# A change to a kernel

A Trainium2 kernel in Tile for eight cores. Each change is traced through the code before it is run; then its result is given, and at the end why.

## The inputs

From the reference program:

~~~python
kernel_name = 'mk_cond_seq_d1_seqx_r4_0dc797'
~~~

The reference program's inputs, by name, type and shape, before any split over the cores:

~~~text
x: bfloat16 [32, 64, 288]
cond_1152: bfloat16 [32, 288]
L0_cond_w_adaln: bfloat16 [288, 1728]
L0_cond_b_adaln: bfloat16 [1728]
L0_cond_w_qkv: bfloat16 [288, 864]
L0_cond_b_qkv: bfloat16 [864]
L0_cond_w_proj: bfloat16 [288, 288]
L0_cond_b_proj: bfloat16 [288]
L0_cond_w_gate: bfloat16 [288, 4]
L0_cond_w1: bfloat16 [4, 288, 1152]
L0_cond_b1: bfloat16 [4, 1152]
L0_cond_w2: bfloat16 [4, 1152, 288]
L0_cond_b2: bfloat16 [4, 288]
~~~

## The kernel

This version passes the check below.

~~~python
import concourse.bass as bass
import concourse.tile as tile
from concourse import mybir
from concourse.kernels.custom_comms.operand import get_peer_info
from concourse.libnrt import ArmIdentity
from concourse.masks import make_identity
F32 = mybir.dt.float32
BF16 = mybir.dt.bfloat16
ALU = mybir.AluOpType
ACTF = mybir.ActivationFunctionType
AX = mybir.AxisListType
ENG = mybir.EngineType
C = 288
KC = 96
NH = 16
HD = 18
NE = 4
H = 1152
NCH = H // 128
EPS = 1e-6
def input_shard_spec():
    return {
        "x": (("core_a", "core_b", "hbm"), None, None),
        "cond_1152": (("core_a", "core_b", "hbm"), None),
    }
def free_ap(ap, dims):
    return bass.AP(ap.tensor, ap.offset, [list(ap.ap[0])] + [list(d) for d in dims])
def rows(k):
    return KC + 1 if k == 2 else KC
def kernel(tc: tile.TileContext, ins: dict, outs: list) -> None:
    nc = tc.nc
    x_d, cond_d = ins["x"], ins["cond_1152"]
    wa_d, ba_d = ins["L0_cond_w_adaln"], ins["L0_cond_b_adaln"]
    wq_d, bq_d = ins["L0_cond_w_qkv"], ins["L0_cond_b_qkv"]
    wp_d, bp_d = ins["L0_cond_w_proj"], ins["L0_cond_b_proj"]
    wg_d = ins["L0_cond_w_gate"]
    w1_d, b1_d = ins["L0_cond_w1"], ins["L0_cond_b1"]
    w2_d, b2_d = ins["L0_cond_w2"], ins["L0_cond_b2"]
    out = outs[0]
    groups = [list(range(8))]
    TT = range(2)
    def split(ap):
        return ap.rearrange("(k p) n -> p k n", p=KC)
    with (
        tc.sbuf_pool(name="const", bufs=1) as cp,
        tc.sbuf_pool(name="work", bufs=2) as wk,
        tc.sbuf_pool(name="hid", bufs=3) as hp,
        tc.psum_pool(name="psA", bufs=3) as psA,
        tc.psum_pool(name="psS", bufs=1) as psS,
        tc.psum_pool(name="psW", bufs=1) as psW,
    ):
        cond = cp.tile([4, C], BF16, name="cond")
        nc.scalar.dma_start(out=cond[:], in_=cond_d[:, :])
        x_sb = cp.tile([128, 2, C], BF16, name="x_sb")
        nc.sync.dma_start(
            out=x_sb[:],
            in_=x_d.rearrange("b n c -> (b n) c").rearrange("(t p) c -> p t c", p=128),
        )
        wa = cp.tile([KC + 1, 3, 6 * C], BF16, name="wa")
        wq = cp.tile([KC + 1, 3, 3 * C], BF16, name="wq")
        wp = cp.tile([KC + 1, 3, C], BF16, name="wp")
        wg = cp.tile([128, 3, NE], BF16, name="wg")
        b2 = cp.tile([128, C], BF16, name="b2")
        b1q = cp.tile([128, 2, 2, 128], BF16, name="b1q")
        b1s = cp.tile([128, 128], BF16, name="b1s")
        ones = cp.tile([128, 128], BF16, name="ones")
        nc.vector.memset(ones[:], 1.0)
        b1r = cp.tile([NE * NCH, 128], BF16, name="b1r")
        w1 = [cp.tile([128, 2, H], BF16, name=f"w1_{e}") for e in range(NE)]
        w1r = cp.tile([128, NE, 2, 128], BF16, name="w1r")
        w1s = cp.tile([128, 128], BF16, name="w1s")
        w2 = [cp.tile([128, NCH, C], BF16, name=f"w2_{e}") for e in range(NE)]
        nc.scalar.dma_start(out=wa[KC : KC + 1, 2, :], in_=ba_d[:].unsqueeze(0))
        nc.sync.dma_start(out=wa[0:KC, :, 0 : 2 * C], in_=split(wa_d[:, 0 : 2 * C]))
        nc.sync.dma_start(out=wq[0:KC], in_=split(wq_d[:, :]))
        nc.sync.dma_start(out=wq[KC : KC + 1, 2, :], in_=bq_d[:].unsqueeze(0))
        nc.sync.dma_start(out=wa[0:KC, :, 2 * C : 6 * C], in_=split(wa_d[:, 2 * C : 6 * C]))
        nc.sync.dma_start(out=wp[0:KC], in_=split(wp_d[:, :]))
        nc.sync.dma_start(out=wp[KC : KC + 1, 2, :], in_=bp_d[:].unsqueeze(0))
        warm = cp.tile([128, 128], BF16, name="warm")
        nc.vector.memset(warm[:], 0.0)
        ident = cp.tile([128, 128], BF16, name="ident")
        make_identity(nc, ident[:])
        nhalf = cp.tile([128, 1], F32, name="nhalf")
        nc.gpsimd.memset(nhalf[:], -0.5)
        hT = cp.tile([KC + 1, 3, 256], BF16, name="hT")
        oT = cp.tile([KC + 1, 3, 256], BF16, name="oT")
        nT = cp.tile([128, 3, 256], BF16, name="nT")
        sT = cp.tile([KC + 1, 3, 4], BF16, name="sT")
        for z in (sT, hT, oT):
            nc.vector.memset(z[KC : KC + 1, 2, :], 1.0)
        vaug = cp.tile([128, 4, NH, HD + 1], BF16, name="vaug")
        nc.gpsimd.memset(vaug[:, :, :, HD : HD + 1], 1.0)
        nc.vector.memset(wg[:], 0.0)
        nc.vector.memset(b2[:], 0.0)
        cwp = [cp.tile([128, 128], BF16, name=f"cwp{t}") for t in TT]
        l8 = [cp.tile([128, 8], F32, name=f"l8_{t}") for t in TT]
        for t in TT:
            nc.vector.memset(cwp[t][:], 0.0)
            nc.vector.memset(l8[t][:], -3e38)
        def load_w1(e):
            nc.sync.dma_start(out=w1[e][:], in_=w1_d[e, 0:256, :].rearrange("(k p) n -> p k n", p=128))
        def load_w2(e):
            nc.sync.dma_start(out=w2[e][:], in_=w2_d[e].rearrange("(k p) n -> p k n", p=128))
        def load_w1r(i):
            for jj in range(2):
                c0 = jj * 512 + i * 128
                nc.sync.dma_start(
                    out=w1r[32 * i : 32 * i + 32, :, jj, :],
                    in_=w1_d[:, 256:288, c0 : c0 + 128].rearrange("e r c -> r e c"),
                )
        load_w1(0)
        load_w1r(0)
        load_w1(1)
        load_w1r(1)
        load_w1r(2)
        load_w2(0)
        load_w1r(3)
        nc.sync.dma_start(out=b1s[0:97:32], in_=b1_d[:, 1024:1152])
        for f in range(NE):
            nc.sync.dma_start(out=w1s[32 * f : 32 * f + 32, :], in_=w1_d[f, 256:288, 1024:1152])
        for e in range(2):
            nc.sync.dma_start(out=b1q[0:97:32, e], in_=b1_d[e, 0:1024].rearrange("(jj i c) -> i jj c", jj=2, i=4))
        load_w1(2)
        nc.sync.dma_start(out=wg[:, 0:2, :], in_=wg_d[0:256, :].rearrange("(k p) n -> p k n", p=128))
        nc.sync.dma_start(out=wg[0:32, 2, :], in_=wg_d[256:288, :])
        load_w2(1)
        nc.sync.dma_start(out=b2[0:NE, :], in_=b2_d[:, :])
        load_w2(2)
        nc.sync.dma_start(out=b1r[:], in_=b1_d.rearrange("e (j c) -> (e j) c", c=128))
        load_w1(3)
        load_w2(3)
        pieces = [(0, 0, C), (1, 0, 160), (1, 160, C)]
        every = [cp.tile([128, 8, C], BF16, name=f"every{t}") for t in TT]
        res = [cp.tile([128, b - a], BF16, name=f"res{i}") for i, (t, a, b) in enumerate(pieces)]
        def bank(shape, dtype, name, tag="big"):
            return {"b": psA, "w": psW}.get(tag[0], psS).tile(shape, dtype, name=name, tag=tag)
        def keep_warm(n, tag="w"):
            wps = bank([128, 128], F32, "wps", tag)
            for _ in range(n):
                nc.tensor.matmul(wps[:], lhsT=warm[:], rhs=warm[:], start=True, stop=True)
        def mod_cols(name, P, wcol, tag="w"):
            ps = bank([P, 2, 3, 4], F32, name, tag)
            for q in range(2):
                for cc in range(3):
                    for k in range(3):
                        nc.tensor.matmul(
                            ps[:, q, cc, :],
                            lhsT=wcol(q, cc, k),
                            rhs=sT[0 : rows(k), k, :],
                            start=(k == 0),
                            stop=(k == 2),
                        )
            sh = cp.tile([P, 3, 4], F32, name=name + "_sh")
            sc = cp.tile([P, 3, 4], F32, name=name + "_sc")
            nc.vector.tensor_scalar(sc[:], ps[:, 1], 1.0, None, op0=ALU.add)
            nc.vector.tensor_copy(sh[:], ps[:, 0])
            return sh, sc
        def layernorm_stats(src, tag, between=None):
            return layernorm_end(layernorm_begin(src, tag), tag, between)
        def layernorm_begin(src, tag):
            st = wk.tile([128, 6], F32, name="st_" + tag, tag="st_" + tag)
            nc.vector.bn_stats(st[:], src)
            return st
        def layernorm_end(st, tag, between=None):
            mv = wk.tile([128, 2], F32, name="mv_" + tag, tag="mv_" + tag)
            nc.vector.bn_aggr(mv[:], st[:])
            if between is not None:
                between()
            ve = wk.tile([128, 1], F32, name="ve_" + tag, tag="ve_" + tag)
            nc.vector.tensor_scalar(ve[:], mv[:, 1:2], EPS, None, op0=ALU.add)
            rs = wk.tile([128, 1], F32, name="rs_" + tag, tag="rs_" + tag)
            nc.gpsimd.tensor_tensor(rs[:], ve[:], nhalf[:], op=ALU.pow)
            return mv, rs
        def layernorm_apply(src, stats, tag):
            mv, rs = stats
            xh = wk.tile([128, C], BF16, name="xh_" + tag, tag="xh_" + tag)
            nc.vector.tensor_scalar(xh[:], src, mv[:, 0:1], rs[:], op0=ALU.subtract, op1=ALU.mult)
            return xh
        def transposed(src, kc=KC, tag="big"):
            ps = bank([kc, 3, 128], BF16, "tp", tag)
            for k in range(3):
                nc.tensor.transpose(ps[:, k, :], src[:, k * kc : (k + 1) * kc], ident[:])
            return ps
        def transposed2(src, kc, tags):
            wide = kc == 128
            pa = bank([kc, 2, 128], BF16, "tpa", tags[0])
            pb = bank([kc, 2 if wide else 1, 128], F32 if wide else BF16, "tpb", tags[1])
            if wide:
                for r in range(4):
                    nc.tensor.matmul(
                        pb[32 * r : 32 * r + 32, 0], lhsT=src[:, 256:C], rhs=ident[:], start=True, stop=True,
                        skip_group_check=True, tile_position=(0, 32 * r),
                    )
            else:
                nc.tensor.transpose(pb[:, 0], src[:, 2 * kc : C], ident[:])
            for k in range(2):
                nc.tensor.transpose(pa[:, k], src[:, k * kc : (k + 1) * kc], ident[:])
            if wide:
                nc.tensor.matmul(
                    pb[:, 1], lhsT=src[:, kc : 2 * kc], rhs=ident[:], start=True, stop=True, skip_group_check=True
                )
            return pa, pb
        def modulate(ps, t, dst, sh, sc):
            kc = sh.shape[0]
            pa, pb = ps
            for k, b in ((2, 0), (2, 1), (0, 0), (0, 1), (1, 0), (1, 1)):
                o = dst[0:kc, k, t * 128 + b * 64 : t * 128 + b * 64 + 64]
                half = slice(b * 64, b * 64 + 64)
                c, h = sc[:, k, 2 * t + b : 2 * t + b + 1], sh[:, k, 2 * t + b : 2 * t + b + 1]
                if k == 2 or (kc == 128 and (k, b) == (1, 1)):
                    nc.scalar.activation(o, pb[:, 2 - k, half], ACTF.Identity, scale=c, bias=h)
                else:
                    nc.vector.tensor_scalar(o, pa[:, k, half], c, h, op0=ALU.mult, op1=ALU.add)
        x1 = [cp.tile([128, C], F32, name=f"x1_{t}") for t in TT]
        gm = [cp.tile([128, 2, C], F32, name=f"gm{t}") for t in TT]
        cols = [slice(t * 128, (t + 1) * 128) for t in TT]
        wqp = cp.tile([KC + 1, 3, 2 * NH * 32], BF16, name="wqp")
        def repack(k, part, copy):
            copy(
                wqp[0 : rows(k), k, part * 512 : part * 512 + 512].rearrange("p (h d) -> p h d", d=32),
                free_ap(wq[0 : rows(k), k, part * C : part * C + 1], [[HD, NH], [1, 32]]),
            )
        srep = cp.tile([KC + 1, 3, 4, 64], BF16, name="srep")
        wam = cp.tile([KC + 1, 3, 2, 4, 32], BF16, name="wam")
        b1c = cp.tile([128, NE * NCH], F32, name="b1c")
        qk = {}
        gps_ = []
        vps, sps_, P, pps, PT, ops_, oS, n2, pj_, tg_ = {}, {}, {}, {}, {}, {}, {}, {}, {}, {}
        def project_qk(t, part, copies, tags=("big",)):
            dst = wk.tile([128, 4, 128], BF16, name=f"qk{part}", tag=f"qk{part}")
            n = 4 // len(tags)
            for h, tag in enumerate(tags):
                ps = bank([128, n, 128], F32, "qk", tag)
                for g in range(n):
                    c0 = part * 512 + (h * n + g) * 128
                    for k in range(3):
                        nc.tensor.matmul(
                            ps[:, g, :],
                            lhsT=wqp[0 : rows(k), k, c0 : c0 + 128],
                            rhs=hT[0 : rows(k), k, cols[t]],
                            start=(k == 0),
                            stop=(k == 2),
                        )
                if copies is not None:
                    copies[h](dst[:, h * n : h * n + n], ps[:])
            qk[t, part] = dst
            return dst, ps
        class project_parts:
            def __init__(self, t, part):
                self.t, self.part, self.g = t, part, 0
                self.dst = wk.tile([128, 4, 128], BF16, name=f"qk{part}", tag=f"qk{part}")
                self.ps = bank([128, 4, 128], F32, "qk")
                qk[t, part] = self.dst
            def step(self):
                g, self.g = self.g, self.g + 1
                c0 = self.part * 512 + g * 128
                for k in range(3):
                    nc.tensor.matmul(
                        self.ps[:, g, :],
                        lhsT=wqp[0 : rows(k), k, c0 : c0 + 128],
                        rhs=hT[0 : rows(k), k, cols[self.t]],
                        start=(k == 0),
                        stop=(k == 2),
                    )
            def copy(self, eng):
                eng(self.dst[:], self.ps[:])
        negm = {}
        def scores(t):
            P[t] = wk.tile([128, 4, 4, 64], BF16, name="P", tag="P")
            negm[t] = wk.tile([128, 4, 4], BF16, name="negm", tag="negm")
            sps_[t] = [bank([128, 4, 64], F32, f"s{i}", f"s{i}") for i in range(4)]
            for g in range(4):
                for i in range(4):
                    for bb in range(2):
                        nc.tensor.matmul(
                            sps_[t][i][64 * bb : 64 * bb + 64, g, :],
                            lhsT=qk[t, 0][32 * i : 32 * i + HD, g, 64 * bb : 64 * bb + 64],
                            rhs=qk[t, 1][32 * i : 32 * i + HD, g, 64 * bb : 64 * bb + 64],
                            start=(g == 0),
                            stop=False,
                            skip_group_check=True,
                            tile_position=(32 * i, 64 * bb),
                        )
        def row_max(t, i):
            nc.vector.tensor_reduce(negm[t][:, i, :], sps_[t][i][:], axis=AX.X, op=ALU.max, negate=True)
        def subtract(t, i):
            nc.tensor.matmul(
                sps_[t][i][:],
                lhsT=ident[:],
                rhs=negm[t][:, i, :].unsqueeze(2).broadcast_to([128, 4, 64]),
                start=False,
                stop=True,
                skip_group_check=True,
            )
        def expo(t, i):
            nc.scalar.activation(P[t][:, i], sps_[t][i][:], ACTF.Exp, scale=float(HD) ** -0.5)
        def values(b):
            ps = bank([128, NH, HD], F32, "vps", {2: "w", 3: "s1"}.get(b, "big"))
            for k in range(3):
                for dup in range(2):
                    nc.tensor.matmul(
                        ps[64 * dup : 64 * dup + 64].rearrange("p h d -> p (h d)"),
                        lhsT=hT[0 : rows(k), k, b * 64 : b * 64 + 64],
                        rhs=wq[0 : rows(k), k, 2 * C : 3 * C],
                        start=(k == 0),
                        stop=(k == 2),
                        tile_position=(0, 64 * dup),
                    )
            vps[b] = ps
        def values_copy(b, copy):
            copy(vaug[:, b, :, 0:HD], vps[b][:])
        def wcol2(q, cc, k):
            if cc < 2:
                c0 = (3 + q) * C + cc * 128
                return wa[0 : rows(k), k, c0 : c0 + 128]
            return wam[0 : rows(k), k, q].rearrange("p r c -> p (r c)")
        def gate_mod(t, q, tag, copy=None):
            j = (2, 5)[q]
            ps = bank([128, C], F32, "gps", tag)
            for k in range(3):
                nc.tensor.matmul(
                    ps[:],
                    lhsT=srep[0 : rows(k), k, 2 * t : 2 * t + 2].rearrange("p b n -> p (b n)"),
                    rhs=wa[0 : rows(k), k, j * C : (j + 1) * C],
                    start=(k == 0),
                    stop=(k == 2),
                )
            if copy is None:
                gps_.append(ps)
            else:
                copy(gm[t][:, q], ps[:])
        def preload_gelu():
            d = wk.tile([1, 1], F32, name="d")
            nc.scalar.activation(d[:], warm[0:1, 0:1], ACTF.Gelu_apprx_tanh)
        for t in TT:
            PT[t] = wk.tile([128, 8, 128], BF16, name="PT", tag="PT")
        def flip(t, half):
            ps = bank([128, 4, 128], BF16, "pps", "s0" if (t, half) == (0, 1) else "big")
            pps[t, half] = ps
            for u in range(4):
                i, gp = 2 * half + u // 2, u % 2
                nc.tensor.transpose(
                    ps[:, u, :], P[t][:, i, 2 * gp : 2 * gp + 2, :].rearrange("p g k -> p (g k)"), ident[:]
                )
        def flip_copy(t, half, copy):
            copy(PT[t][:, 4 * half : 4 * half + 4], pps[t, half][:])
        def mix(t, half):
            if half == 0:
                ops_[t] = [
                    bank([128, 8, HD + 1], F32, f"ops{h2}", ("big", "s2", "s3")[t * (1 + h2)]) for h2 in range(2)
                ]
            ops = ops_[t]
            for j in range(4 * half, 4 * half + 4):
                i, gp = j // 2, j % 2
                for h2 in range(2):
                    for bb in range(2):
                        nc.tensor.matmul(
                            ops[h2][64 * bb : 64 * bb + 64, j, :],
                            lhsT=PT[t][64 * h2 : 64 * h2 + 64, j, 64 * bb : 64 * bb + 64],
                            rhs=vaug[64 * h2 : 64 * h2 + 64, 2 * t + bb, 8 * gp + 4 * h2 + i, :],
                            start=True,
                            stop=True,
                            skip_group_check=True,
                            tile_position=(64 * h2, 64 * bb),
                        )
        def normalise(t):
            normalise_a(t)
            normalise_b(t)
        rc = {}
        def normalise_a(t):
            rc[t] = wk.tile([128, 2, 8, 1], F32, name="r", tag="r")
            for h2 in range(2):
                nc.vector.reciprocal(rc[t][:, h2], ops_[t][h2][:, :, HD : HD + 1])
        def normalise_b(t):
            r = rc[t]
            o_sb = wk.tile([128, NH, HD], BF16, name="o_sb", tag="o_sb")
            oS[t] = o_sb
            o_v = o_sb[:].rearrange("p (gp h2 i) d -> p h2 i gp d", gp=2, h2=2, i=4)
            ops = ops_[t]
            for h2 in range(2):
                nc.vector.tensor_tensor(
                    o_v[:, h2],
                    ops[h2][:, :, 0:HD].rearrange("p (i gp) d -> p i gp d", gp=2),
                    r[:, h2].rearrange("p (i gp) d -> p i gp d", gp=2).broadcast_to([128, 4, 2, HD]),
                    op=ALU.mult,
                )
        def turn(t):
            ps = transposed(oS[t][:].rearrange("p h d -> p (h d)"), KC, ("big", "w")[t])
            nc.scalar.copy(oT[0:KC, :, cols[t]], ps[:])
        def project(t):
            pj = bank([128, C], F32, "pj", "big")
            for k in range(3):
                nc.tensor.matmul(
                    pj[:],
                    lhsT=oT[0 : rows(k), k, cols[t]],
                    rhs=wp[0 : rows(k), k, :],
                    start=(k == 0),
                    stop=(k == 2),
                )
            pj_[t] = pj
        def residual(t):
            t2 = wk.tile([128, C], F32, name="t2", tag="t1")
            nc.vector.tensor_tensor(t2[:], pj_[t][:], gm[t][:, 0], op=ALU.mult)
            nc.vector.tensor_tensor(x1[t][:], t2[:], x_sb[:, t, :], op=ALU.add)
        cwT = [wk.tile([128, 128], BF16, name=f"cwT{t}", tag=f"cwT{t}") for t in TT]
        def logits(t):
            lg = bank([128, NE], F32, "lg")
            for k in range(3):
                nc.tensor.matmul(lg[:], lhsT=nT[:, k, cols[t]], rhs=wg[:, k, :], start=(k == 0), stop=(k == 2))
            nc.vector.tensor_copy(l8[t][:, 0:NE], lg[:])
        def gates(t):
            l = l8[t]
            m8 = wk.tile([128, 8], F32, name="m8", tag="m8")
            nc.vector.max(m8[:], l[:])
            nm = wk.tile([128, 1], F32, name="nm", tag="nm")
            nc.vector.tensor_scalar(nm[:], m8[:, 0:1], m8[:, 1:2], -0.5, op0=ALU.add, op1=ALU.mult)
            tg = wk.tile([128, NE], F32, name="tg", tag="tg")
            nc.scalar.activation(tg[:], l[:, 0:NE], ACTF.Tanh, bias=nm[:])
            tg_[t] = m8, tg
        cw = [cp.tile([128, NE], F32, name=f"cw{t}") for t in TT]
        def weights(t):
            l = l8[t]
            m8, tg = tg_[t]
            nc.vector.tensor_scalar(tg[:], tg[:], 0.5, 0.5, op0=ALU.mult, op1=ALU.add)
            nc.vector.scalar_tensor_tensor(
                cw[t][:], l[:, 0:NE], m8[:, 1:2], tg[:], op0=ALU.is_ge, op1=ALU.mult
            )
            nc.vector.tensor_copy(cwp[t][:, 0:NE], cw[t][:])
        def weights_turn(t):
            cps = bank([128, 128], BF16, "cps")
            nc.tensor.transpose(cps[:], cwp[t][:], ident[:])
            nc.vector.tensor_copy(cwT[t][:], cps[:])
        def bias_cols():
            ps = bank([128, NE * NCH], BF16, "b1ps")
            nc.tensor.transpose(ps[:], b1r[:], ident[0 : NE * NCH, 0 : NE * NCH])
            nc.vector.tensor_copy(b1c[:], ps[:])
        with tc.manual_schedule(engines={ENG.PE, ENG.DVE, ENG.Activation, ENG.Pool}):
            V, A = nc.vector.tensor_copy, nc.scalar.copy
            keep_warm(32)
            th = wk.tile([4, C], F32, name="th")
            nc.scalar.activation(th[:], cond[:], ACTF.Tanh, scale=0.5)
            sl = wk.tile([4, C], BF16, name="sl")
            st1 = [layernorm_stats(x_sb[:, 0, :], "a0")]
            nc.vector.scalar_tensor_tensor(sl[:], th[:], 1.0, cond[:], op0=ALU.add, op1=ALU.mult)
            slps = psA.tile([KC, 3, 4], BF16, name="slps", tag="big")
            for k in range(3):
                nc.tensor.transpose(slps[:, k, :], sl[:, k * KC : (k + 1) * KC], ident[0:4, 0:4])
            def halve():
                nc.vector.tensor_scalar(sT[0:KC], slps[:], 0.5, None, op0=ALU.mult)
            st1.append(layernorm_stats(x_sb[:, 1, :], "a1", halve))
            keep_warm(4)
            repack(0, 0, A)
            xh1 = [layernorm_apply(x_sb[:, t, :], st1[t], f"a{t}") for t in TT]
            for part in range(2):
                repack(2, part, nc.gpsimd.tensor_copy)
            repack(1, 0, V)
            nc.gpsimd.tensor_copy(srep[0:KC], sT[0:KC].unsqueeze(3).broadcast_to([KC, 3, 4, 64]))
            nc.gpsimd.memset(srep[KC : KC + 1, 2], 1.0)
            for k in range(3):
                nc.gpsimd.tensor_copy(
                    wam[0 : rows(k), k],
                    free_ap(wa[0 : rows(k), k, 3 * C + 256 : 3 * C + 257], [[C, 2], [0, 4], [1, 32]]),
                )
            sh1, sc1 = mod_cols(
                "m1", KC, lambda q, cc, k: wa[0 : rows(k), k, q * C + cc * KC : q * C + (cc + 1) * KC], "big"
            )
            tp = [transposed2(xh1[t], KC, (f"s{2 * t}", f"s{2 * t + 1}")) for t in TT]
            modulate(tp[0], 0, hT, sh1, sc1)
            repack(1, 1, V)
            repack(0, 1, A)
            modulate(tp[1], 1, hT, sh1, sc1)
            keep_warm(17)
            project_qk(0, 0, (A,))
            project_qk(0, 1, (A, V), ("s0", "s1"))
            values(0)
            values_copy(0, A)
            scores(0)
            values(1)
            for i in range(4):
                row_max(0, i)
            values_copy(1, A)
            q1 = project_parts(1, 0)
            q1.step()
            subtract(0, 0)
            expo(0, 0)
            q1.step()
            subtract(0, 1)
            expo(0, 1)
            q1.step()
            subtract(0, 2)
            expo(0, 2)
            subtract(0, 3)
            expo(0, 3)
            flip(0, 0)
            flip_copy(0, 0, V)
            q1.step()
            k1 = project_parts(1, 1)
            k1.step()
            flip(0, 1)
            flip_copy(0, 1, V)
            q1.copy(A)
            k1.step()
            k1.step()
            k1.step()
            k1.copy(A)
            mix(0, 0)
            mix(0, 1)
            values(2)
            scores(1)
            normalise(0)
            values_copy(2, A)
            turn(0)
            for i in range(4):
                row_max(1, i)
            gate_mod(0, 0, "w")
            subtract(1, 0)
            expo(1, 0)
            A(gm[0][:, 0], gps_.pop()[:])
            project(0)
            for i in range(1, 4):
                subtract(1, i)
                expo(1, i)
            residual(0)
            gate_mod(1, 1, "w", A)
            flip(1, 0)
            flip_copy(1, 0, A)
            flip(1, 1)
            flip_copy(1, 1, A)
            values(3)
            preload_gelu()
            st2 = {0: layernorm_stats(x1[0][:], "b0")}
            values_copy(3, V)
            n2[0] = layernorm_apply(x1[0][:], st2[0], "b0")
            sh2, sc2 = mod_cols("m2", 128, wcol2)
            mix(1, 0)
            mix(1, 1)
            tp2 = transposed2(n2[0], 128, ("big", "big"))
            gate_mod(1, 0, "big")
            normalise(1)
            modulate(tp2, 0, nT, sh2, sc2)
            turn(1)
            keep_warm(4, "s0")
            A(gm[1][:, 0], gps_.pop()[:])
        with tc.collective(replica_groups=groups, shared_outs=[e[:] for e in every], sems=3) as cc:
            plan = {(t, e): (e, 128 * t, 128 * t + 128) for t in TT for e in range(2)}
            plan[2] = (2, 0, 256)
            plan[3] = (3, 0, 256)
            chunks = [(j, j % 4, j // 4) for j in range(8)] + [(8, 4, 0)]
            def hidden(group, hooks={}):
                e, c0, c1 = group
                n = c1 - c0
                early = n == 128
                nslots = (2, 2, 2, 2, 1)
                banks = [bank([128, nslots[i], n], F32, f"hps{i}", f"s{i}" if i < 4 else "w") for i in range(5)]
                for bias in (True, False)[0 if early else 1 :]:
                    for j, i, s_ in chunks:
                        r = 32 * (e if j == 8 else i)
                        if bias:
                            lhsT = b1s[r : r + 1] if j == 8 else b1q[r : r + 1, e, s_, :]
                            rhs = ones[r : r + 1, :]
                        else:
                            lhsT = w1s[r : r + 32, :] if j == 8 else w1r[r : r + 32, e, s_, :]
                            rhs = nT[r : r + 32, 2, c0:c1]
                        nc.tensor.matmul(
                            banks[i][:, s_, :], lhsT=lhsT, rhs=rhs, start=(s_ == 0 and bias == early), stop=False,
                            skip_group_check=True, tile_position=(r, 0),
                        )
                hs = [hp.tile([128, nslots[i], n], BF16, name=f"hs{i}", tag=f"hs{i}") for i in range(5)]
                if -1 in hooks:
                    hooks[-1]()
                for b_ in range(5):
                    mine = [u for u in chunks if u[1] == b_]
                    for j, i, s_ in mine:
                        for k in range(2):
                            nc.tensor.matmul(
                                banks[i][:, s_, :], lhsT=w1[e][:, k, j * 128 : (j + 1) * 128], rhs=nT[:, k, c0:c1],
                                start=False, stop=(k == 1), skip_group_check=True,
                            )
                    if early:
                        nc.scalar.activation(hs[b_][:], banks[b_][:], ACTF.Gelu_apprx_tanh)
                    for j, i, s_ in mine if not early else ():
                        g = e * NCH + j
                        nc.scalar.activation(
                            hs[i][:, s_, :], banks[i][:, s_, :], ACTF.Gelu_apprx_tanh, bias=b1c[:, g : g + 1]
                        )
                    if b_ in hooks:
                        hooks[b_]()
                return hs
            order = sorted(chunks, key=lambda u: (u[1], u[2]))
            acc = {}
            def expert_out(t, group, hs, a, b, part):
                e, c0, c1 = group
                o0 = 128 * t - c0
                if (t, e, a) not in acc:
                    acc[t, e, a] = bank([128, b - a], F32, f"acc{t}_{e}_{a}")
                for u in order[part]:
                    j, i, s_ = u
                    nc.tensor.matmul(
                        acc[t, e, a][:], lhsT=hs[i][:, s_, o0 : o0 + 128], rhs=w2[e][:, j, a:b],
                        start=(u == order[0]), stop=(u == order[-1]),
                    )
            run = [cp.tile([128, C], F32, name=f"run{t}") for t in TT]
            base = [cp.tile([128, C], F32, name=f"base{t}") for t in TT]
            gw = [cp.tile([128, 2, C], F32, name=f"gw{t}") for t in TT]
            def add_expert(t, e):
                ps = acc[t, e, 0]
                if e == 0:
                    nc.vector.tensor_scalar(run[t][:], ps[:], cw[t][:, 0:1], None, op0=ALU.mult)
                elif e == 1:
                    nc.vector.scalar_tensor_tensor(
                        run[t][:], ps[:], cw[t][:, 1:2], run[t][:], op0=ALU.mult, op1=ALU.add
                    )
                else:
                    tmp = wk.tile([128, C], F32, name="tmp2", tag="tmp2")
                    nc.vector.tensor_tensor(tmp[:], ps[:], gw[t][:, 0], op=ALU.mult)
                    nc.vector.tensor_tensor(base[t][:], base[t][:], tmp[:], op=ALU.add)
            def add_bias(t):
                ps = bank([128, C], F32, "c2")
                nc.tensor.matmul(ps[:], lhsT=cwT[t][:], rhs=b2[:], start=True, stop=True)
                nc.vector.tensor_tensor(run[t][:], run[t][:], ps[:], op=ALU.add)
            def make_base(t):
                nc.vector.tensor_tensor(base[t][:], run[t][:], gm[t][:, 1], op=ALU.mult)
                for i in range(2):
                    nc.vector.tensor_scalar(gw[t][:, i], gm[t][:, 1], cw[t][:, 2 + i : 3 + i], None, op0=ALU.mult)
                nc.vector.tensor_tensor(base[t][:], base[t][:], x1[t][:], op=ALU.add)
            def finish(p):
                t, a, b = pieces[p]
                tmp = wk.tile([128, b - a], F32, name="tmp", tag="tmp")
                nc.vector.tensor_tensor(tmp[:], acc[t, 3, a][:], gw[t][:, 1, a:b], op=ALU.mult)
                nc.vector.tensor_tensor(res[p][:], tmp[:], base[t][:, a:b], op=ALU.add)
            arms = {int(a.logical): a for a in (ArmIdentity(k, n=128) for k in range(128))}
            out_v = out.rearrange("b n c -> (b n) c").rearrange("(r t p) c -> p r t c", r=8, t=2)
            def send(n):
                t, a, b = pieces[n]
                for arm in tc.SwitchCoreId([ENG.Pool, ENG.SP], n=128):
                    rank = arm.logical % 8
                    root = arms[arm.logical - rank]
                    if rank != 0:
                        peer = get_peer_info(arm.pa, root.pa)
                        cc.remote_dma(
                            every[t][:, rank, a:b],
                            res[n][:],
                            remote_sem=cc.sems[n],
                            pid=peer.peer_pid,
                            routing_id=peer.peer_routing_id,
                            dma_engine_mask=peer.peer_dma_mask,
                        )
                    else:
                        total = 0
                        for r in range(1, 8):
                            src = arms[arm.logical + r]
                            total += bin(get_peer_info(src.pa, arm.pa).peer_dma_mask).count("1")
                        if n == 0:
                            cc.wait_entry_barrier(synchronizes=[e[:] for e in every])
                        nc.sync.dma_start(out=out_v[:, 0, t, a:b], in_=res[n][:])
                        for m in {0: (0,), 1: (), 2: (1, 2)}[n]:
                            cc.wait_inc(cc.sems[m], total, acquire=[every[t][:]])
                        if n != 1:
                            nc.sync.dma_start(out=out_v[:, 1:8, t, :], in_=every[t][:, 1:8, :])
            V = nc.vector.tensor_copy
            with tc.manual_schedule(engines={ENG.PE, ENG.DVE, ENG.Activation}):
                tp2 = [None]
                def flip_second():
                    tp2[0] = transposed2(n2[1], 128, ("big", "big"))
                hs = {}
                def first(key, hooks={}):
                    hs[key] = hidden(plan[key], hooks)
                def second(t, key, part=slice(None), a=0, b=C):
                    expert_out(t, plan[key], hs[key], a, b, part)
                logits(0)
                first((0, 0))
                gates(0)
                project(1)
                residual(1)
                weights(0)
                gate_mod(0, 1, "big", A)
                second(0, (0, 0))
                bn1 = layernorm_begin(x1[1][:], "b1")
                mv1, rs1 = layernorm_end(bn1, "b1")
                add_expert(0, 0)
                n2[1] = layernorm_apply(x1[1][:], (mv1, rs1), "b1")
                first((0, 1))
                flip_second()
                modulate(tp2[0], 1, nT, sh2, sc2)
                second(0, (0, 1), slice(0, 6))
                logits(1)
                first((1, 0))
                gates(1)
                second(0, (0, 1), slice(6, 9))
                weights(1)
                add_expert(0, 1)
                weights_turn(0)
                first((1, 1))
                add_bias(0)
                make_base(0)
                second(1, (1, 0))
                add_expert(1, 0)
                bias_cols()
                weights_turn(1)
                first(2)
                add_bias(1)
                second(1, (1, 1))
                add_expert(1, 1)
                make_base(1)
                first(3)
                second(0, 2)
                add_expert(0, 2)
                second(0, 3)
                finish(0)
                send(0)
                second(1, 2)
                add_expert(1, 2)
                for p in (1, 2):
                    second(1, 3, a=pieces[p][1], b=pieces[p][2])
                    finish(p)
                    send(p)
~~~

## The check

Each version is built for the chip and then run in the instruction-level simulator with its race detector on. The run must end, and the outputs must be finite and agree with the reference within bounds. A version can fail by a data race, a semaphore race, a deadlock, NaN or inf, wrong values, a read of memory that it has not written, or a refusal by the build. The simulator fills memory that was never written with NaN and refuses most reads of bytes that still belong to an earlier tile. Tile gives a tile its slot at its first write; tiles of one tag take their slots in the order in which the code first writes them, while other ready work may be reordered; a deadlock over slots is found when the kernel is built.

## Change 1, to the kernel above

~~~diff
--- before.py
+++ after.py
@@ -116,7 +116,7 @@
         load_w1r(2)
         load_w2(0)
         load_w1r(3)
-        nc.sync.dma_start(out=b1s[0:97:32], in_=b1_d[:, 1024:1152])
+        nc.sync.dma_start(out=b1s[32:65:32], in_=b1_d[0:2, 1024:1152])
         for f in range(NE):
             nc.sync.dma_start(out=w1s[32 * f : 32 * f + 32, :], in_=w1_d[f, 256:288, 1024:1152])
         for e in range(2):
@@ -515,8 +515,8 @@
                 row_max(1, i)
             gate_mod(0, 0, "w")
             subtract(1, 0)
+            A(gm[0][:, 0], gps_.pop()[:])
             expo(1, 0)
-            A(gm[0][:, 0], gps_.pop()[:])
             project(0)
             for i in range(1, 4):
                 subtract(1, i)
@@ -535,13 +535,15 @@
             sh2, sc2 = mod_cols("m2", 128, wcol2)
             mix(1, 0)
             mix(1, 1)
+            gate_mod(1, 0, "s0")
             tp2 = transposed2(n2[0], 128, ("big", "big"))
-            gate_mod(1, 0, "big")
             normalise(1)
             modulate(tp2, 0, nT, sh2, sc2)
+            gate_mod(0, 1, "big")
             turn(1)
-            keep_warm(4, "s0")
-            A(gm[1][:, 0], gps_.pop()[:])
+            keep_warm(4, "s1")
+            V(gm[1][:, 0], gps_[0][:])
+            A(gm[0][:, 1], gps_[1][:])
         with tc.collective(replica_groups=groups, shared_outs=[e[:] for e in every], sems=3) as cc:
             plan = {(t, e): (e, 128 * t, 128 * t + 128) for t in TT for e in range(2)}
             plan[2] = (2, 0, 256)
@@ -555,7 +557,7 @@
                 banks = [bank([128, nslots[i], n], F32, f"hps{i}", f"s{i}" if i < 4 else "w") for i in range(5)]
                 for bias in (True, False)[0 if early else 1 :]:
                     for j, i, s_ in chunks:
-                        r = 32 * (e if j == 8 else i)
+                        r = 32 * (e + bias if j == 8 else i)
                         if bias:
                             lhsT = b1s[r : r + 1] if j == 8 else b1q[r : r + 1, e, s_, :]
                             rhs = ones[r : r + 1, :]
@@ -673,11 +675,10 @@
                 gates(0)
                 project(1)
                 residual(1)
-                weights(0)
-                gate_mod(0, 1, "big", A)
                 second(0, (0, 0))
                 bn1 = layernorm_begin(x1[1][:], "b1")
                 mv1, rs1 = layernorm_end(bn1, "b1")
+                weights(0)
                 add_expert(0, 0)
                 n2[1] = layernorm_apply(x1[1][:], (mv1, rs1), "b1")
                 first((0, 1))
~~~

### Trace

1. The hunks in order.
- H1: the `b1s` load goes from partitions 0, 32, 64, 96 (four bias rows) to partitions 32 and 64 (`b1_d[0:2, 1024:1152]`).
- H2: on ScalarE, the copy of `gm[0][:, 0]` moves in front of `expo(1, 0)`.
- H3: `gate_mod(1, 0)` moves before `tp2` and from tag "big" to "s0". `gate_mod(0, 1, "big")` is added after `modulate`. `keep_warm` moves to "s1". Two copies now index `gps_[0]` and `gps_[1]`.
- H4: in `hidden`, `r = 32 * (e + bias if j == 8 else i)`.
- H5: `weights(0)` moves behind `layernorm_end`, and the later `gate_mod(0, 1, "big", A)` goes.

2. H1 and H4, values. Does each bias matmul still meet its own row? The expression parses as `(e + bias) if j == 8 else i`. For e=0 with bias True, j=8 gives r=32, and partition 32 holds `b1_d[0, 1024:1152]`. For e=1, r=64 holds row 1. With bias False, r=0 and r=32, matching `w1s[32 * f : 32 * f + 32, :]`. For e=2 and e=3, `early` is false, so only bias False runs and r=64 or 96. Slice `32:65:32` names two partitions against a two-row source. `ones` is set on all 128 partitions. Partitions 0 and 96 of `b1s` are unwritten and never read. Values and operands agree.

3. H4, row tiles. What changes is `tile_position=(r, 0)`. `banks[4]` has tag "w", one slot of `psW`, shape [128, 1, 128] in one bank. Its first writer, for e=0, is the bias matmul at (32, 0) with K=1, `start=True`. Its second is the `w1s` matmul at (0, 0) with K=32, `start=False`. For e=1 the positions are (64, 0) and (32, 0). Both writers cover all 128 output partitions, so they share bank and quadrants. Before the change both had r=32*e, one row tile. Chunks 0 to 7 still keep one row tile per bank, since j=0 and j=4 use bank s0 and row 0, j=1 and j=5 use s1 and row 32, and so on.

4. Is anything placed between those two writers? The PE order for (0, 0) is bias j=0..8, then weights j=0..8. After bias j=8 on row group 32 come weights j=0 (row 0), 1 (32), 2 (64), 3 (96), 4 (0), 5 (32), 6 (64), 7 (96), then j=8 on row 0. No semaphore wait among them covers the bias j=8 matmul: both writers are TensorE instructions, and no read of bank "w" by another engine falls between. Only queue order remains.

5. Is queue order enough? The Trainium skill's PSUM page says that different row tiles may not access one bank at the same time, that the ISA does not restrict this, and that software must synchronise them; two such TensorE writes raise the collision error or give wrong sums. Its TensorE page says that matmuls in distinct row groups run concurrently, about 4 ns apart in start, with starts and ends in program order.

6. The counter-argument: j=1 and j=5 occupy row group 32 between the two, so bias j=8 would have streamed before j=1 starts there, and weights j=8 starts later than j=5. For e=1 the same part is played by j=2 and j=6 on row 64. That makes real overlap on the chip improbable. It is a distance of a few matmuls, though, not a wait: the later j=8 matmul, on row 0, has no ordering edge of its own with the earlier one on row 32. Tile inserts only queue order for two TensorE accesses, and queue order does not cover row tiles. Whether the detector credits the chain through a third matmul is not printed. The hazard stays open and is the leading finding.

7. Do later matmuls close it? The `w1[e]` matmuls have K=128 and span all row groups, but they come after both writers. They order nothing between them.

8. H2. `gate_mod(0, 0, "w")` appends before the pop, and the list then holds one tile. ScalarE reads it, then runs `expo(1, 0)`, whose `subtract(1, 0)` follows the gate matmuls on PE. PE waits on nothing behind that copy. This is a plain swap on one queue.

9. H3, list contents. The earlier pop emptied `gps_`, and `gate_mod(1, 1, "w", A)` copies directly without appending. So index 0 is `gate_mod(1, 0)` and index 1 is `gate_mod(0, 1)`. `V(gm[1][:, 0], ...)` and `A(gm[0][:, 1], ...)` use j=2 and j=5 as wanted. [128, 288] matches on both sides, and 288 fp32 fit a bank.

10. H3, slots. Tag "s0" was last held by `scores(1)`, read by `expo(1, 0)`, well before. Its new tenant is read by V before `first((0, 0))` claims "s0". Tag "s1" held `values(3)`, released by `values_copy(3, V)`. For "big" (3 slots), the tenants are flip(1,0), flip(1,1), pa, pb, gate(0,1), then `lg`. gate(0,1) needs only older tenants, whose readers precede it; `lg` needs pa, whose readers are in `modulate`. `turn(1)` uses "w" after `m2`'s two DVE copies. No reader of a tile sits behind its successor's writer, so no slot cycle forms.

11. H3, consumers. `gm[1][:, 0]` is written before `residual(1)` reads it, and `gm[0][:, 1]` before `make_base(0)`. Both readers are later and Tile tracks both tiles.

12. H5. `weights(0)` writes `cw[0]` and `cwp[0]`; first readers are `add_expert(0, 0)`, now directly after it, and `weights_turn(0)`, much later. `m8` and `tg` have two slots, and only `gates(1)` allocates again. Removing the later gate tile frees a "big" slot and takes no needed write with it, because step 9 supplies it.

13. Weighing. Values, slots, names and orders in H2, H3 and H5 hold. The open fault is in bank "w": bias and weight matmuls from different row tiles, with no wait between. It would be met in the first `hidden` call, as a PSUM bank conflict between two unordered TensorE writes. The uncertainty is the chain in step 6, which could let the version through. The forecast is a data race.

Verdict before the run: it fails with a data race (chance of passing: 32 in 100).

### Result

The version failed with a data race.

~~~text
concourse.bass_interp.WorkerRaceCondition: Worker process crashed during simulation: 1 (exit code 1), 2 (exit code 1), 3 (exit code 1), 4 (exit code 1), 5 (exit code 1), 6 (exit code 1), 7 (exit code 1), 8 (exit code 1)
Worker 1 raised bass_rust.PsumBankConflict: PSUM bank conflict (core 0): PE WRITE(hps4_771) and the earlier PE WRITE(hps4_771) both use PSUM bank 7, partitions 0-31, and nothing orders them: the earlier instruction is PE instruction #732 and engine PE is only synchronized with PE instructions through #708. PSUM collision: two Tensor Engine matmuls from different row tiles (stationary operands at SBUF partitions 32 and 0, tiling mode 32x128) write the same PSUM bank quadrant (partitions 0-127 and 0-127) without ordering. The PE array runs different row tiles of one tiling mode concurrently; on  [cut]
Prior Instruction I-780 :  PE Matmult wait:S[Activation_88]>=32 out=[dt.float32@hps4_771_set:[[128, 128], [1, 128]]] in=[dt.bfloat16@ones_123_set+4096:[[128, 1], [1, 128]], dt.bfloat16@b1s_122_set+4096:[[128, 1], [1, 128]]] start_tensor_calc=True stop_tensor_calc=False tile_size=(32, 128) tile_position=(32, 0) ldweights=False  layer=timed_kernel
Current Instruction I-789 :  PE Matmult out=[dt.float32@hps4_771_set:[[128, 128], [1, 128]]] in=[dt.bfloat16@nT_154_set+512:[[768, 32], [1, 128]], dt.bfloat16@w1s_131_set:[[128, 32], [1, 128]]] start_tensor_calc=False stop_tensor_calc=False tile_size=(32, 128) tile_position=(0, 0) ldweights=False  layer=timed_kernel
Prior Instruction Traceback:
File "kernel.py", line 674, in kernel
first((0, 0))
File "kernel.py", line 670, in first
hs[key] = hidden(plan[key], hooks)
File "kernel.py", line 567, in hidden
nc.tensor.matmul(
~~~

## Why change 1 failed

Another version passed the same check. Against the failing version (the hunks that bear on the fault; 3 others are left out):

~~~diff
--- before.py
+++ after.py
@@ -116,9 +115,9 @@
         load_w1r(2)
         load_w2(0)
         load_w1r(3)
-        nc.sync.dma_start(out=b1s[32:65:32], in_=b1_d[0:2, 1024:1152])
         for f in range(NE):
             nc.sync.dma_start(out=w1s[32 * f : 32 * f + 32, :], in_=w1_d[f, 256:288, 1024:1152])
+        nc.sync.dma_start(out=b1r[:], in_=b1_d.rearrange("e (j c) -> (e j) c", c=128))
         for e in range(2):
             nc.sync.dma_start(out=b1q[0:97:32, e], in_=b1_d[e, 0:1024].rearrange("(jj i c) -> i jj c", jj=2, i=4))
         load_w1(2)
@@ -556,16 +554,15 @@
                 nslots = (2, 2, 2, 2, 1)
                 banks = [bank([128, nslots[i], n], F32, f"hps{i}", f"s{i}" if i < 4 else "w") for i in range(5)]
                 for bias in (True, False)[0 if early else 1 :]:
-                    for j, i, s_ in chunks:
-                        r = 32 * (e + bias if j == 8 else i)
+                    for j, i, s_ in chunks[0 : 8 if bias else 9]:
+                        r = 32 * (e if j == 8 else i)
                         if bias:
-                            lhsT = b1s[r : r + 1] if j == 8 else b1q[r : r + 1, e, s_, :]
-                            rhs = ones[r : r + 1, :]
+                            lhsT, rhs = b1q[r : r + 1, e, s_, :], ones[r : r + 1, :]
                         else:
                             lhsT = w1s[r : r + 32, :] if j == 8 else w1r[r : r + 32, e, s_, :]
                             rhs = nT[r : r + 32, 2, c0:c1]
                         nc.tensor.matmul(
-                            banks[i][:, s_, :], lhsT=lhsT, rhs=rhs, start=(s_ == 0 and bias == early), stop=False,
+                            banks[i][:, s_, :], lhsT=lhsT, rhs=rhs, start=(s_ == 0 and (bias == early or j == 8)), stop=False,
                             skip_group_check=True, tile_position=(r, 0),
                         )
                 hs = [hp.tile([128, nslots[i], n], BF16, name=f"hs{i}", tag=f"hs{i}") for i in range(5)]
@@ -579,15 +576,15 @@
                                 banks[i][:, s_, :], lhsT=w1[e][:, k, j * 128 : (j + 1) * 128], rhs=nT[:, k, c0:c1],
                                 start=False, stop=(k == 1), skip_group_check=True,
                             )
-                    if early:
+                    if b_ in hooks:
+                        hooks[b_]()
+                    if early and b_ < 4:
                         nc.scalar.activation(hs[b_][:], banks[b_][:], ACTF.Gelu_apprx_tanh)
-                    for j, i, s_ in mine if not early else ():
+                    for j, i, s_ in mine if not early or b_ == 4 else ():
                         g = e * NCH + j
                         nc.scalar.activation(
                             hs[i][:, s_, :], banks[i][:, s_, :], ACTF.Gelu_apprx_tanh, bias=b1c[:, g : g + 1]
                         )
-                    if b_ in hooks:
-                        hooks[b_]()
                 return hs
             order = sorted(chunks, key=lambda u: (u[1], u[2]))
             acc = {}
@@ -671,7 +668,7 @@
                 def second(t, key, part=slice(None), a=0, b=C):
                     expert_out(t, plan[key], hs[key], a, b, part)
                 logits(0)
-                first((0, 0))
+                first((0, 0), {4: bias_cols})
                 gates(0)
                 project(1)
                 residual(1)
~~~

The fault is in `hidden`: `r = 32 * (e + bias if j == 8 else i)`. For e=0, chunk 8's bias matmul gets r=32 and its `w1s` matmul r=0. Both write `banks[4]`, tag "w". The message's I-780 (`ones`, `b1s`, position (32, 0), start True) is that bias matmul, and I-789 (`nT`, `w1s`, position (0, 0)) is nine instructions later: weight chunks 0 to 8. Only the PE queue stands between them. The rule, from the Trainium skill's PSUM page and repeated in the message, is that different row tiles may not write one bank quadrant at the same time, and software must order them. In the passing kernel both matmuls used `32 * e`, one row tile, so queue order sufficed.

The repair cures it. `chunks[0 : 8 if bias else 9]` gives chunk 8 no bias matmul, and `(bias == early or j == 8)` makes its `w1s` matmul the first writer with start. The bias now enters through `bias=b1c[:, g : g + 1]`, filled by the hook `{4: bias_cols}` ahead of that activation, its `b1r` load moved earlier.

On a chip the pages put the harm at error 1004 or wrong sums if the two overlap. Whether they would, with chunks 1 and 5 on row 32 in between, no page settles and no run shows.

The trace in hindsight. The forecast was right, with the right pair and bank: steps 3 to 5 decided it. Step 6's doubt, whether the detector credits the chain through another matmul on row 32, is settled: it does not.

Step 8 is false in "PE waits on nothing behind that copy": `flip(1, 0)` reads what `expo(1, 0)` wrote, and `expo(1, 0)` now stands behind the copy. No cycle follows, because the copy needs only earlier gate matmuls.

Step 10 is too definite in "`lg` needs pa": `transposed2` first writes `pb`, and `lg` may follow `pb` instead. `modulate` reads that too, so the closure stands.

To carry over. When an edit changes the start partition of one operand in a matmul accumulation with 32-row tiles, list the row tile of every writer of that PSUM bank. Two different row tiles of one tiling mode on one bank quadrant need an ordering stronger than the TensorE queue.
